# A change to a kernel

A Trainium2 kernel in raw Bass. Each change is traced through the code before it is run; then its result is given, and at the end why.

## The inputs

From the reference program:

~~~python
kernel_name = 'mk_rec_standalone_d1_rec_r8_6376e6'
_drawn_inputs = setup_inputs
def setup_inputs(seed: int=0):
    np.random.seed(seed)
    _w = jnp.asarray
    def _rec_inputs():
        import jax
        import jax.numpy as jnp
        _rk = jax.random.key(seed)
        r_x = -0.00103678 + 1.00048 * jax.random.normal(jax.random.fold_in(_rk, 1), (512, 40, 16), jnp.float32)
        return r_x
    r_x = _rec_inputs()
    def _L0_rec_setup():
        import jax, jax.numpy as jnp
        import numpy as np
        B, M, D = (256, 40, 16)
        LAYERS = [128, 128, 128]
        key = jax.random.key(seed)
        ks = jax.random.split(key, 8)
        s = 0.05
        x = jax.random.normal(ks[0], (B, M, D), jnp.float32)
        w0 = jax.random.normal(ks[1], (128, M * M), jnp.float32) * s
        b0 = jax.random.normal(ks[2], (128,), jnp.float32) * s
        w1 = jax.random.normal(ks[3], (128, 64 * M), jnp.float32) * s
        b1 = jax.random.normal(ks[4], (128,), jnp.float32) * s
        w2 = jax.random.normal(ks[5], (128, 64 * M), jnp.float32) * s
        b2 = jax.random.normal(ks[6], (128,), jnp.float32) * s
        wl = jax.random.normal(ks[7], (1, 64 * 3), jnp.float32) * s
        return {'x': x, 'w0': w0, 'b0': b0, 'w1': w1, 'b1': b1, 'w2': w2, 'b2': b2, 'wl': wl}
    _L0_rec_all = _L0_rec_setup()
    _L0_rec_in = {k: v for k, v in _L0_rec_all.items() if k in ('w0', 'b0', 'w1', 'b1', 'w2', 'b2', 'wl')}
    del _L0_rec_all
    return {'r_x': r_x, 'L0_rec_w0': _L0_rec_in['w0'], 'L0_rec_b0': _L0_rec_in['b0'], 'L0_rec_w1': _L0_rec_in['w1'], 'L0_rec_b1': _L0_rec_in['b1'], 'L0_rec_w2': _L0_rec_in['w2'], 'L0_rec_b2': _L0_rec_in['b2'], 'L0_rec_wl': _L0_rec_in['wl']}
def setup_inputs(seed=0):
    import zlib
    import numpy as np
    out = dict(_drawn_inputs(seed))
    spreads = {}
    factors = {'L0_rec_b2': 8.0}
    for name, (base, spread) in spreads.items():
        noise = np.random.default_rng([zlib.crc32(name.encode()), seed]).standard_normal(out[name].shape)
        drawn = base * np.exp(spread * noise) if base else spread * noise
        out[name] = jnp.asarray(drawn.astype(out[name].dtype))
    for name, factor in factors.items():
        out[name] = (out[name] * factor).astype(out[name].dtype)
    return out
~~~

## The kernel

This version passes the check below.

~~~python
import concourse.bass as bass
from concourse import mybir
from contextlib import ExitStack
B, M, D = 512, 40, 16
N = B * D
O = 128
H = O // 2
CHUNK = 1024
CHUNKS = N // CHUNK
BANK = 512
HALVES = CHUNK // BANK
CB = CHUNK // D
SHIFTS = M // 2 + 1
SPT = 3
T0 = SHIFTS // SPT
P0 = M * SPT
COPIES = 8
XROWS = M + SHIFTS - 1
T1 = M // 2
GT = 4
GROUPS = T1 // GT
ZT = 2
ZSLOTS = 4
I0 = (T0 + ZT - 1) // ZT
I1 = T1 // ZT
GI = GT // ZT
FIRST = I0 + I1
STEP = I0 + 2 * I1
MARK = 4
def cin_kernel(nc, x, x8, w0a, w0b, w1, w2, bias, wl, out):
    fp32 = mybir.dt.float32
    ALU = mybir.AluOpType
    RELU = mybir.ActivationFunctionType.Relu
    AX = mybir.AxisListType.X
    ctx = ExitStack()
    with ctx:
        def sb(name, shape):
            return ctx.enter_context(nc.sbuf_tensor(name, shape, fp32))
        def pb(name, shape):
            return ctx.enter_context(nc.psum_tensor(name, shape, fp32))
        def sem(name):
            return ctx.enter_context(nc.semaphore(name))
        w0a_sb = sb("w0a_sb", [P0, T0, O])
        w0b_sb = sb("w0b_sb", [P0, T0, O])
        w0_sb = sb("w0_sb", [P0, T0, O])
        w1_sb = sb("w1_sb", [128, T1, O])
        w2_sb = sb("w2_sb", [128, T1, H])
        bias_sb = sb("bias_sb", [128, 3])
        wl_sb = sb("wl_sb", [128, 2])
        own = sb("own", [P0, CHUNK])
        shifted = sb("shifted", [P0, T0, CHUNK])
        fields = sb("fields", [128, T1, CHUNK])
        z = sb("z", [128, ZSLOTS, ZT, CHUNK])
        direct01 = sb("direct01", [128, CHUNK])
        direct2 = sb("direct2", [128, BANK])
        feat01 = sb("feat01", [128, B])
        feat2 = sb("feat2", [H, B])
        y_sb = sb("y_sb", [1, B])
        acc0 = pb("acc0", [128, CHUNK])
        acc1 = pb("acc1", [128, CHUNK])
        acc2 = pb("acc2", [128, BANK])
        y_ps = pb("y_ps", [1, B])
        w0_here = sem("w0_here")
        w1_here = sem("w1_here")
        w2_here = sem("w2_here")
        small_here = sem("small_here")
        w0_summed = sem("w0_summed")
        own_here = sem("own_here")
        shifted_here = [sem(f"shifted_here{k}") for k in range(I0)]
        fields_here = [sem(f"fields_here{g}") for g in range(GROUPS)]
        z_made = sem("z_made")
        z_used = sem("z_used")
        acc2_read = sem("acc2_read")
        direct0_out = sem("direct0_out")
        direct1_out = sem("direct1_out")
        prev0_made = sem("prev0_made")
        prev1_made = sem("prev1_made")
        copy_made = sem("copy_made")
        feat01_done = sem("feat01_done")
        feat2_done = sem("feat2_done")
        y_done = sem("y_done")
        y_copied = sem("y_copied")
        y_stored = sem("y_stored")
        def tiles0(k):
            return ZT * k, min(ZT * (k + 1), T0)
        block = ctx.enter_context(nc.Block())
        @block.sync
        def _(sp):
            def load_own(c):
                src = bass.AP(x.tensor, x.offset + c * CHUNK, [[N, M], [0, SPT], [1, CHUNK]])
                sp.dma_start(own[:, :], src).then_inc(own_here, 16)
            def load_shifted(c, k):
                a, b = tiles0(k)
                for t in range(a, b):
                    src = bass.AP(x.tensor, x.offset + SPT * t * N + c * CHUNK, [[N, M], [N, SPT], [1, CHUNK]])
                    sp.dma_start(shifted[:, t, :], src).then_inc(shifted_here[k], 16)
            def load_fields(c, g):
                for j in range(GT * g, GT * (g + 1)):
                    src = bass.AP(x8.tensor, x8.offset + 2 * j * COPIES * N + c * CHUNK,
                                  [[N, 2 * COPIES], [0, H // COPIES], [1, CHUNK]])
                    sp.dma_start(fields[:, j, :], src).then_inc(fields_here[g], 16)
            load_own(0)
            load_shifted(0, 0)
            sp.dma_start(w0a_sb[:], w0a).then_inc(w0_here, 16)
            sp.dma_start(w0b_sb[:], w0b).then_inc(w0_here, 16)
            for k in range(1, I0):
                load_shifted(0, k)
            sp.dma_start(bias_sb[:], bias).then_inc(small_here, 16)
            sp.dma_start(wl_sb[:], wl).then_inc(small_here, 16)
            load_fields(0, 0)
            sp.dma_start(w1_sb[:], w1).then_inc(w1_here, 16)
            for g in range(1, GROUPS):
                load_fields(0, g)
            sp.dma_start(w2_sb[:], w2).then_inc(w2_here, 16)
            sp.wait_ge(z_made, I0)
            load_own(1)
            for k in range(I0):
                load_shifted(1, k)
            def turn(c, shifted_too):
                base = FIRST + STEP * c
                if shifted_too:
                    sp.wait_ge(z_made, base + I0)
                    load_own(c + 2)
                    for k in range(I0):
                        load_shifted(c + 2, k)
                for g in range(GROUPS):
                    sp.wait_ge(z_made, base + I0 + GI * (g + 1))
                    load_fields(c + 1, g)
            with sp.Fori(0, CHUNKS - 2) as c:
                turn(c, True)
            turn(CHUNKS - 2, False)
            sp.wait_ge(y_copied, 1)
            sp.dma_start(out, y_sb[0:1, :]).then_inc(y_stored, 16)
            sp.wait_ge(y_stored, 16)
        @block.vector
        def _(dve):
            def slot_free(n, slot_wait):
                if slot_wait:
                    dve.wait_ge(z_used, n - ZSLOTS + 1)
            def products0(c, n, slot, slot_wait=True):
                for k in range(I0):
                    a, b = tiles0(k)
                    if k == 0:
                        dve.wait_ge(own_here, 16 * (c + 1))
                    dve.wait_ge(shifted_here[k], 16 * (b - a) * (c + 1))
                    slot_free(n + k, slot_wait)
                    nc.vector.tensor_tensor(
                        z[0:P0, (slot + k) % ZSLOTS, 0:b - a, :], shifted[:, a:b, :],
                        own[:, None, :].to_broadcast([P0, b - a, CHUNK]), ALU.mult).then_inc(z_made, 1)
            def products12(n, slot, prev, k):
                slot_free(n + k, True)
                nc.vector.tensor_tensor(
                    z[:, (slot + k) % ZSLOTS, :, :],
                    prev[:, None, :].to_broadcast([128, ZT, CHUNK]),
                    fields[:, ZT * k:ZT * (k + 1), :], ALU.mult).then_inc(z_made, 1)
            def layer1(c, n, slot, sum2):
                dve.wait_ge(prev0_made, c + 1)
                for k in range(I1):
                    if k == MARK and sum2:
                        feature2(c - 1)
                    if k % GI == 0:
                        dve.wait_ge(fields_here[k // GI], 16 * GT * (c + 1))
                    products12(n, slot, acc0, k)
            def layer2(c, n, slot):
                dve.wait_ge(prev1_made, c + 1)
                for k in range(I1):
                    products12(n, slot, acc1, k)
            def feature01(c):
                dve.wait_ge(direct0_out, c + 1)
                dve.wait_ge(direct1_out, c + 1)
                nc.vector.tensor_reduce(feat01[:, bass.ds(c * CB, CB)],
                                        direct01[:, :].rearrange("p (b d) -> p b d", d=D),
                                        AX, ALU.add).then_inc(feat01_done, 1)
            def feature2(c):
                dve.wait_ge(acc2_read, c + 1)
                for i in range(HALVES):
                    nc.vector.tensor_reduce(feat2[:, bass.ds(c * CB + i * (CB // 2), CB // 2)],
                                            direct2[H * i:H * (i + 1), :].rearrange("p (b d) -> p b d", d=D),
                                            AX, ALU.add).then_inc(feat2_done, 1)
            dve.wait_ge(w0_here, 32)
            nc.vector.tensor_tensor(w0_sb[:], w0a_sb[:], w0b_sb[:], ALU.add).then_inc(w0_summed, 1)
            products0(0, 0, 0, slot_wait=False)
            layer1(0, I0, I0 % ZSLOTS, False)
            s = FIRST % ZSLOTS
            with dve.Fori(0, CHUNKS - 1) as c:
                n = FIRST + STEP * c
                products0(c + 1, n, s)
                feature01(c)
                layer2(c, n + I0, s + I0)
                layer1(c + 1, n + I0 + I1, s + I0 + I1, True)
            c = CHUNKS - 1
            feature01(c)
            layer2(c, FIRST + STEP * c, s)
            feature2(c)
            dve.wait_ge(y_done, 1)
            nc.vector.tensor_copy(y_sb[0:1, :], y_ps[0:1, :]).then_inc(y_copied, 1)
        @block.scalar
        def _(act):
            def evacuate(c, used, layer, acc, direct_out, prev_made):
                act.wait_ge(z_used, used)
                nc.scalar.activation(direct01[H * layer:H * (layer + 1), :], acc[H:O, :], RELU,
                                     bias=bias_sb[H:O, layer:layer + 1]).then_inc(direct_out, 1)
                act.wait_ge(direct_out, c + 1)
                nc.scalar.activation(acc[H:O, :], acc[0:H, :], RELU,
                                     bias=bias_sb[0:H, layer:layer + 1]).then_inc(copy_made, 1)
                act.wait_ge(copy_made, 2 * c + layer + 1)
                nc.scalar.activation(acc[0:H, :], acc[0:H, :], RELU,
                                     bias=bias_sb[0:H, layer:layer + 1]).then_inc(prev_made, 1)
            def evacuate2(c, used):
                act.wait_ge(z_used, used)
                nc.scalar.activation(direct2[:, :], acc2[:, :], RELU, bias=bias_sb[:, 2:3]).then_inc(acc2_read, 1)
            act.wait_ge(small_here, 32)
            evacuate(0, I0, 0, acc0, direct0_out, prev0_made)
            evacuate(0, FIRST, 1, acc1, direct1_out, prev1_made)
            with act.Fori(0, CHUNKS - 1) as c:
                n = FIRST + STEP * c
                act.wait_ge(feat01_done, c + 1)
                evacuate(c + 1, n + I0, 0, acc0, direct0_out, prev0_made)
                evacuate2(c, n + I0 + I1)
                evacuate(c + 1, n + STEP, 1, acc1, direct1_out, prev1_made)
            evacuate2(CHUNKS - 1, FIRST + STEP * (CHUNKS - 1) + I1)
        @block.tensor
        def _(pe):
            def layer0(n, slot):
                for k in range(I0):
                    a, b = tiles0(k)
                    pe.wait_ge(z_made, n + k + 1)
                    for t in range(a, b):
                        for h in range(HALVES):
                            last = nc.tensor.matmul(acc0[:, BANK * h:BANK * (h + 1)], w0_sb[:, t, :],
                                                    z[0:P0, (slot + k) % ZSLOTS, t - a, BANK * h:BANK * (h + 1)],
                                                    start=t == 0, stop=t == T0 - 1)
                    last.then_inc(z_used, 1)
            def layer1(n, slot):
                for k in range(I1):
                    pe.wait_ge(z_made, n + k + 1)
                    for t in range(ZT * k, ZT * (k + 1)):
                        for h in range(HALVES):
                            last = nc.tensor.matmul(acc1[:, BANK * h:BANK * (h + 1)], w1_sb[:, t, :],
                                                    z[:, (slot + k) % ZSLOTS, t % ZT, BANK * h:BANK * (h + 1)],
                                                    start=t == 0, stop=t == T1 - 1)
                    last.then_inc(z_used, 1)
            def layer2(n, slot):
                for k in range(I1):
                    pe.wait_ge(z_made, n + k + 1)
                    for t in range(ZT * k, ZT * (k + 1)):
                        for h in range(HALVES):
                            last = nc.tensor.matmul(acc2[H * h:H * (h + 1), :], w2_sb[:, t, :],
                                                    z[:, (slot + k) % ZSLOTS, t % ZT, BANK * h:BANK * (h + 1)],
                                                    start=t == 0, stop=t == T1 - 1)
                    last.then_inc(z_used, 1)
            pe.wait_ge(w0_summed, 1)
            layer0(0, 0)
            pe.wait_ge(w1_here, 16)
            layer1(I0, I0 % ZSLOTS)
            pe.wait_ge(w2_here, 16)
            s = FIRST % ZSLOTS
            with pe.Fori(0, CHUNKS - 1) as c:
                n = FIRST + STEP * c
                layer0(n, s)
                layer2(n + I0, s + I0)
                layer1(n + I0 + I1, s + I0 + I1)
            c = CHUNKS - 1
            layer2(FIRST + STEP * c, s)
            pe.wait_ge(feat01_done, CHUNKS)
            pe.wait_ge(feat2_done, HALVES * CHUNKS)
            nc.tensor.matmul(y_ps[0:1, :], wl_sb[:, 0:1], feat01[:, :], start=True, stop=False)
            nc.tensor.matmul(y_ps[0:1, :], wl_sb[0:H, 1:2], feat2[:, :], start=False, stop=True).then_inc(y_done, 1)
def kernel(r_x, L0_rec_w0, L0_rec_b0, L0_rec_w1, L0_rec_b1, L0_rec_w2, L0_rec_b2, L0_rec_wl):
    import numpy as np
    import concourse.bacc as bacc
    from concourse.bass_utils import run_bass_kernel_spmd
    fp32 = mybir.dt.float32
    xt = np.ascontiguousarray(np.asarray(r_x).transpose(1, 0, 2)).reshape(M, N)
    w0 = np.asarray(L0_rec_w0).reshape(O, M, M)
    m, t, i = np.meshgrid(np.arange(M), np.arange(T0), np.arange(SPT), indexing="ij")
    shift = SPT * t + i
    other = (m + shift) % M
    a = w0[:, m, other].transpose(1, 3, 2, 0)
    b = w0[:, other, m].transpose(1, 3, 2, 0)
    single = ((shift == 0) | (shift == M // 2)).transpose(0, 2, 1)
    b = np.where(single[..., None], np.zeros_like(b), b)
    def rows12(w):
        return np.asarray(w).reshape(O, H, T1, 2).transpose(3, 1, 2, 0).reshape(128, T1, O)
    b0, b1, b2 = (np.asarray(v) for v in (L0_rec_b0, L0_rec_b1, L0_rec_b2))
    wl = np.asarray(L0_rec_wl)[0]
    arrays = {
        "x": np.concatenate([xt, xt], 0)[:XROWS],
        "x8": np.repeat(xt, COPIES, 0),
        "w0a": a.reshape(P0, T0, O),
        "w0b": b.reshape(P0, T0, O),
        "w1": rows12(L0_rec_w1),
        "w2": rows12(L0_rec_w2)[:, :, H:],
        "bias": np.stack([b0, b1, np.concatenate([b2[H:], b2[H:]])], 1),
        "wl": np.stack([wl[:2 * H], np.concatenate([wl[2 * H:], wl[2 * H:]])], 1),
    }
    arrays = {k: np.ascontiguousarray(v) for k, v in arrays.items()}
    nc = bacc.Bacc("TRN2", target_bir_lowering=False, num_devices=1)
    args = [nc.dram_tensor(k, v.shape, fp32, kind="ExternalInput").ap() for k, v in arrays.items()]
    out = nc.dram_tensor("y", (B, 1), fp32, kind="ExternalOutput").ap()
    cin_kernel(nc, *args, out.rearrange("b one -> one b"))
    return run_bass_kernel_spmd(nc, [arrays], core_ids=[0]).results[0]["y"]
~~~

## The check

Each version is built for the chip and then run in the instruction-level simulator with its race detector on. The run must end, and the outputs must be finite and agree with the reference within bounds. A version can fail by a data race, a semaphore race, a deadlock, NaN or inf, wrong values, a read of memory that it has not written, or a refusal by the build. The simulator fills memory that was never written with NaN and refuses most reads of bytes that still belong to an earlier tile.

## Change 1, to the kernel above

~~~diff
--- before.py
+++ after.py
@@ -5,294 +5,432 @@
 N = B * D
 O = 128
 H = O // 2
-CHUNK = 1024
+CHUNK = 512
 CHUNKS = N // CHUNK
-BANK = 512
-HALVES = CHUNK // BANK
+HALF = CHUNK // 2
 CB = CHUNK // D
-SHIFTS = M // 2 + 1
 SPT = 3
-T0 = SHIFTS // SPT
+T0 = (M // 2 + 1) // SPT
 P0 = M * SPT
+STARTS = M + SPT - 1
+T1 = M // 2
+G = 4
+GROUPS = T1 // G
 COPIES = 8
-XROWS = M + SHIFTS - 1
-T1 = M // 2
-GT = 4
-GROUPS = T1 // GT
-ZT = 2
-ZSLOTS = 4
-I0 = (T0 + ZT - 1) // ZT
-I1 = T1 // ZT
-GI = GT // ZT
-FIRST = I0 + I1
-STEP = I0 + 2 * I1
-MARK = 4
-def cin_kernel(nc, x, x8, w0a, w0b, w1, w2, bias, wl, out):
+PAIR = 2
+PAIRS = (T0 + PAIR - 1) // PAIR
+RING = 2
+LOOP_FROM, LOOP_TO = 2, CHUNKS - 2
+def cin_kernel(nc, xs, xf, w0a, w0b, w1, w2, bias, wl, out):
     fp32 = mybir.dt.float32
+    fp32r = mybir.dt.float32r
     ALU = mybir.AluOpType
     RELU = mybir.ActivationFunctionType.Relu
     AX = mybir.AxisListType.X
     ctx = ExitStack()
     with ctx:
-        def sb(name, shape):
-            return ctx.enter_context(nc.sbuf_tensor(name, shape, fp32))
+        def sb(name, shape, dt=fp32):
+            return ctx.enter_context(nc.sbuf_tensor(name, shape, dt))
         def pb(name, shape):
             return ctx.enter_context(nc.psum_tensor(name, shape, fp32))
         def sem(name):
             return ctx.enter_context(nc.semaphore(name))
-        w0a_sb = sb("w0a_sb", [P0, T0, O])
-        w0b_sb = sb("w0b_sb", [P0, T0, O])
         w0_sb = sb("w0_sb", [P0, T0, O])
-        w1_sb = sb("w1_sb", [128, T1, O])
+        w1_hi = sb("w1_hi", [128, T1, O], fp32r)
+        w1_lo = sb("w1_lo", [128, T1, O], fp32r)
         w2_sb = sb("w2_sb", [128, T1, H])
         bias_sb = sb("bias_sb", [128, 3])
-        wl_sb = sb("wl_sb", [128, 2])
+        wl_sb = sb("wl_sb", [128, 3])
         own = sb("own", [P0, CHUNK])
-        shifted = sb("shifted", [P0, T0, CHUNK])
-        fields = sb("fields", [128, T1, CHUNK])
-        z = sb("z", [128, ZSLOTS, ZT, CHUNK])
+        shifted = sb("shifted", [P0, T0 * CHUNK])
+        fields = [sb(f"fields{p}", [128, T1 * CHUNK]) for p in range(2)]
+        z0 = sb("z0", [P0, RING, PAIR * CHUNK])
+        z1 = sb("z1", [128, RING, G * CHUNK])
+        z1_hi = sb("z1_hi", [128, RING, G * CHUNK], fp32r)
+        z1_lo = sb("z1_lo", [128, RING, G * CHUNK], fp32r)
+        z2 = sb("z2", [128, RING, G * CHUNK])
         direct01 = sb("direct01", [128, CHUNK])
-        direct2 = sb("direct2", [128, BANK])
-        feat01 = sb("feat01", [128, B])
+        direct2 = sb("direct2", [128, HALF])
+        feat01 = sb("feat01", [128, B + CB])
         feat2 = sb("feat2", [H, B])
         y_sb = sb("y_sb", [1, B])
+        raw = fields[1][:, 2 * G * CHUNK:]
+        w1_raw = raw[:, 0:T1 * O]
+        w0a_raw = raw[0:P0, T1 * O:(T1 + T0) * O]
+        w0b_raw = raw[0:P0, (T1 + T0) * O:(T1 + 2 * T0) * O]
+        RAW_GROUPS = range(2, GROUPS)
+        own_ps = pb("own_ps", [P0, CHUNK])
         acc0 = pb("acc0", [128, CHUNK])
+        prev0 = pb("prev0", [128, CHUNK])
         acc1 = pb("acc1", [128, CHUNK])
-        acc2 = pb("acc2", [128, BANK])
+        prev1 = pb("prev1", [128, CHUNK])
+        acc2 = pb("acc2", [128, HALF])
         y_ps = pb("y_ps", [1, B])
         w0_here = sem("w0_here")
         w1_here = sem("w1_here")
         w2_here = sem("w2_here")
         small_here = sem("small_here")
         w0_summed = sem("w0_summed")
+        w1_hi_made = sem("w1_hi_made")
+        w1_lo_made = sem("w1_lo_made")
         own_here = sem("own_here")
-        shifted_here = [sem(f"shifted_here{k}") for k in range(I0)]
-        fields_here = [sem(f"fields_here{g}") for g in range(GROUPS)]
-        z_made = sem("z_made")
-        z_used = sem("z_used")
-        acc2_read = sem("acc2_read")
+        own_in_psum = sem("own_in_psum")
+        shifted_here = [sem(f"shifted_here{k}") for k in range(PAIRS)]
+        fields_here = [[sem(f"fields{p}_here{g}") for g in range(GROUPS)] for p in range(2)]
+        z0_made = sem("z0_made")
+        z0_used = sem("z0_used")
+        z1_made = sem("z1_made")
+        z1_hi_made = sem("z1_hi_made")
+        z1_lo_made = sem("z1_lo_made")
+        z1_used = sem("z1_used")
+        z2_made = sem("z2_made")
+        z2_used = sem("z2_used")
         direct0_out = sem("direct0_out")
         direct1_out = sem("direct1_out")
+        direct2_out = sem("direct2_out")
         prev0_made = sem("prev0_made")
         prev1_made = sem("prev1_made")
-        copy_made = sem("copy_made")
+        feat_cleared = sem("feat_cleared")
         feat01_done = sem("feat01_done")
         feat2_done = sem("feat2_done")
         y_done = sem("y_done")
         y_copied = sem("y_copied")
         y_stored = sem("y_stored")
-        def tiles0(k):
-            return ZT * k, min(ZT * (k + 1), T0)
+        def pair(k):
+            return PAIR * k, min(PAIR * (k + 1), T0)
+        def turns(eng, turn, loop_to=LOOP_TO):
+            for c in range(-2, LOOP_FROM):
+                turn(c, c % 2)
+            with eng.Fori(LOOP_FROM, loop_to, 2) as c:
+                turn(c, 0)
+                turn(c + 1, 1)
+            for c in range(loop_to, CHUNKS):
+                turn(c, c % 2)
+        def parts(c):
+            if isinstance(c, int):
+                return c + 2 < CHUNKS, 0 <= c + 1 < CHUNKS, c >= 0
+            return True, True, True
         block = ctx.enter_context(nc.Block())
         @block.sync
         def _(sp):
-            def load_own(c):
-                src = bass.AP(x.tensor, x.offset + c * CHUNK, [[N, M], [0, SPT], [1, CHUNK]])
+            def load_own(q):
+                src = bass.AP(xs.tensor, xs.offset + q * (STARTS * T0 * CHUNK),
+                              [[T0 * CHUNK, M], [0, SPT], [1, CHUNK]])
                 sp.dma_start(own[:, :], src).then_inc(own_here, 16)
-            def load_shifted(c, k):
-                a, b = tiles0(k)
-                for t in range(a, b):
-                    src = bass.AP(x.tensor, x.offset + SPT * t * N + c * CHUNK, [[N, M], [N, SPT], [1, CHUNK]])
-                    sp.dma_start(shifted[:, t, :], src).then_inc(shifted_here[k], 16)
-            def load_fields(c, g):
-                for j in range(GT * g, GT * (g + 1)):
-                    src = bass.AP(x8.tensor, x8.offset + 2 * j * COPIES * N + c * CHUNK,
-                                  [[N, 2 * COPIES], [0, H // COPIES], [1, CHUNK]])
-                    sp.dma_start(fields[:, j, :], src).then_inc(fields_here[g], 16)
+            def load_shifted(q, k):
+                a, b = pair(k)
+                src = bass.AP(xs.tensor, xs.offset + q * (STARTS * T0 * CHUNK) + a * CHUNK,
+                              [[T0 * CHUNK, M], [T0 * CHUNK, SPT], [1, (b - a) * CHUNK]])
+                sp.dma_start(shifted[:, a * CHUNK:b * CHUNK], src).then_inc(shifted_here[k], 16)
+            def load_fields(q, parity, g):
+                src = bass.AP(xf.tensor, xf.offset + (q * GROUPS + g) * (2 * COPIES * G * CHUNK),
+                              [[G * CHUNK, 2 * COPIES], [0, H // COPIES], [1, G * CHUNK]])
+                sp.dma_start(fields[parity][:, g * G * CHUNK:(g + 1) * G * CHUNK],
+                             src).then_inc(fields_here[parity][g], 16)
             load_own(0)
             load_shifted(0, 0)
-            sp.dma_start(w0a_sb[:], w0a).then_inc(w0_here, 16)
-            sp.dma_start(w0b_sb[:], w0b).then_inc(w0_here, 16)
-            for k in range(1, I0):
+            sp.dma_start(w0a_raw, w0a).then_inc(w0_here, 16)
+            sp.dma_start(w0b_raw, w0b).then_inc(w0_here, 16)
+            for k in range(1, PAIRS):
                 load_shifted(0, k)
             sp.dma_start(bias_sb[:], bias).then_inc(small_here, 16)
             sp.dma_start(wl_sb[:], wl).then_inc(small_here, 16)
-            load_fields(0, 0)
-            sp.dma_start(w1_sb[:], w1).then_inc(w1_here, 16)
-            for g in range(1, GROUPS):
-                load_fields(0, g)
-            sp.dma_start(w2_sb[:], w2).then_inc(w2_here, 16)
-            sp.wait_ge(z_made, I0)
-            load_own(1)
-            for k in range(I0):
-                load_shifted(1, k)
-            def turn(c, shifted_too):
-                base = FIRST + STEP * c
-                if shifted_too:
-                    sp.wait_ge(z_made, base + I0)
-                    load_own(c + 2)
-                    for k in range(I0):
-                        load_shifted(c + 2, k)
-                for g in range(GROUPS):
-                    sp.wait_ge(z_made, base + I0 + GI * (g + 1))
-                    load_fields(c + 1, g)
-            with sp.Fori(0, CHUNKS - 2) as c:
-                turn(c, True)
-            turn(CHUNKS - 2, False)
+            load_fields(0, 0, 0)
+            sp.dma_start(w1_raw, w1).then_inc(w1_here, 16)
+            def turn(c, parity):
+                if not isinstance(c, int) or c + 3 < CHUNKS:
+                    sp.wait_ge(own_in_psum, c + 3)
+                    load_own(c + 3)
+                    for k in range(PAIRS):
+                        sp.wait_ge(z0_made, PAIRS * (c + 2) + k + 1)
+                        load_shifted(c + 3, k)
+                if isinstance(c, int) and c == -2:
+                    for g in range(1, GROUPS):
+                        load_fields(0, 0, g)
+                    sp.dma_start(w2_sb[:], w2).then_inc(w2_here, 16)
+                elif isinstance(c, int) and c == -1:
+                    for g in range(GROUPS):
+                        if g == RAW_GROUPS[0]:
+                            sp.wait_ge(w0_summed, 1)
+                            sp.wait_ge(w1_lo_made, 1)
+                        load_fields(1, 1, g)
+                elif not isinstance(c, int) or c + 2 < CHUNKS:
+                    for g in range(GROUPS):
+                        sp.wait_ge(z2_made, GROUPS * c + g + 1)
+                        load_fields(c + 2, parity, g)
+            turns(sp, turn, loop_to=LOOP_TO - 2)
             sp.wait_ge(y_copied, 1)
             sp.dma_start(out, y_sb[0:1, :]).then_inc(y_stored, 16)
             sp.wait_ge(y_stored, 16)
         @block.vector
         def _(dve):
-            def slot_free(n, slot_wait):
-                if slot_wait:
-                    dve.wait_ge(z_used, n - ZSLOTS + 1)
-            def products0(c, n, slot, slot_wait=True):
-                for k in range(I0):
-                    a, b = tiles0(k)
-                    if k == 0:
-                        dve.wait_ge(own_here, 16 * (c + 1))
-                    dve.wait_ge(shifted_here[k], 16 * (b - a) * (c + 1))
-                    slot_free(n + k, slot_wait)
-                    nc.vector.tensor_tensor(
-                        z[0:P0, (slot + k) % ZSLOTS, 0:b - a, :], shifted[:, a:b, :],
-                        own[:, None, :].to_broadcast([P0, b - a, CHUNK]), ALU.mult).then_inc(z_made, 1)
-            def products12(n, slot, prev, k):
-                slot_free(n + k, True)
+            def product0(q, k):
+                a, b = pair(k)
+                if k == 0:
+                    dve.wait_ge(own_in_psum, q + 1)
+                dve.wait_ge(shifted_here[k], 16 * (q + 1))
+                if not isinstance(q, int) or PAIRS * q + k >= RING:
+                    dve.wait_ge(z0_used, PAIRS * q + k - RING + 1)
                 nc.vector.tensor_tensor(
-                    z[:, (slot + k) % ZSLOTS, :, :],
-                    prev[:, None, :].to_broadcast([128, ZT, CHUNK]),
-                    fields[:, ZT * k:ZT * (k + 1), :], ALU.mult).then_inc(z_made, 1)
-            def layer1(c, n, slot, sum2):
-                dve.wait_ge(prev0_made, c + 1)
-                for k in range(I1):
-                    if k == MARK and sum2:
-                        feature2(c - 1)
-                    if k % GI == 0:
-                        dve.wait_ge(fields_here[k // GI], 16 * GT * (c + 1))
-                    products12(n, slot, acc0, k)
-            def layer2(c, n, slot):
-                dve.wait_ge(prev1_made, c + 1)
-                for k in range(I1):
-                    products12(n, slot, acc1, k)
-            def feature01(c):
-                dve.wait_ge(direct0_out, c + 1)
-                dve.wait_ge(direct1_out, c + 1)
-                nc.vector.tensor_reduce(feat01[:, bass.ds(c * CB, CB)],
-                                        direct01[:, :].rearrange("p (b d) -> p b d", d=D),
+                    z0[:, k % RING, 0:(b - a) * CHUNK].rearrange("p (t n) -> p t n", n=CHUNK),
+                    own_ps[:, None, :].to_broadcast([P0, b - a, CHUNK]),
+                    shifted[:, a * CHUNK:b * CHUNK].rearrange("p (t n) -> p t n", n=CHUNK),
+                    ALU.mult).then_inc(z0_made, 1)
+            def product(z, slot, prev, parity, g):
+                return nc.vector.tensor_tensor(
+                    z[:, slot, :].rearrange("p (t n) -> p t n", n=CHUNK),
+                    prev[:, None, :].to_broadcast([128, G, CHUNK]),
+                    fields[parity][:, g * G * CHUNK:(g + 1) * G * CHUNK].rearrange("p (t n) -> p t n", n=CHUNK),
+                    ALU.mult)
+            def product1(q, parity, g):
+                if g == 0:
+                    dve.wait_ge(prev0_made, q + 1)
+                dve.wait_ge(fields_here[parity][g], 8 * (q - parity) + 16)
+                if not isinstance(q, int) or GROUPS * q + g >= RING:
+                    dve.wait_ge(z1_lo_made, GROUPS * q + g - RING + 1)
+                product(z1, (GROUPS * parity + g) % RING, prev0, parity, g).then_inc(z1_made, 1)
+            def product2(q, parity, g):
+                if g == 0:
+                    dve.wait_ge(prev1_made, q + 1)
+                if not isinstance(q, int) or GROUPS * q + g >= RING:
+                    dve.wait_ge(z2_used, GROUPS * q + g - RING + 1)
+                product(z2, (GROUPS * parity + g) % RING, prev1, parity, g).then_inc(z2_made, 1)
+            def sum01(c, rows=slice(0, 128)):
+                if rows.start == 0:
+                    dve.wait_ge(direct0_out, c + 2)
+                if rows.stop == 128:
+                    dve.wait_ge(direct1_out, c + 1)
+                nc.vector.tensor_reduce(feat01[rows, bass.ds((c + 1) * CB, CB)],
+                                        direct01[rows, :].rearrange("p (b d) -> p b d", d=D),
                                         AX, ALU.add).then_inc(feat01_done, 1)
-            def feature2(c):
-                dve.wait_ge(acc2_read, c + 1)
-                for i in range(HALVES):
-                    nc.vector.tensor_reduce(feat2[:, bass.ds(c * CB + i * (CB // 2), CB // 2)],
+            def sum2(q):
+                dve.wait_ge(direct2_out, q + 1)
+                for i in range(2):
+                    nc.vector.tensor_reduce(feat2[:, bass.ds(q * CB + i * (CB // 2), CB // 2)],
                                             direct2[H * i:H * (i + 1), :].rearrange("p (b d) -> p b d", d=D),
                                             AX, ALU.add).then_inc(feat2_done, 1)
+            def turn(c, parity):
+                layer0, layer1, layer2 = parts(c)
+                def p0(k):
+                    if layer0:
+                        product0(c + 2, k)
+                def p1(g):
+                    if layer1:
+                        product1(c + 1, 1 - parity, g)
+                def p2(g):
+                    if layer2:
+                        product2(c, parity, g)
+                p1(0)
+                p0(0)
+                p0(1)
+                p1(1)
+                p0(2)
+                p0(3)
+                p2(0)
+                p1(2)
+                if not isinstance(c, int) or 0 <= c < CHUNKS - 1:
+                    sum01(c)
+                elif c == -1:
+                    sum01(c, slice(0, H))
+                elif c == CHUNKS - 1:
+                    sum01(c, slice(H, 128))
+                p2(1)
+                p1(3)
+                if not isinstance(c, int) or c >= 1:
+                    sum2(c - 1)
+                p2(2)
+                p1(4)
+                p2(3)
+                p2(4)
             dve.wait_ge(w0_here, 32)
-            nc.vector.tensor_tensor(w0_sb[:], w0a_sb[:], w0b_sb[:], ALU.add).then_inc(w0_summed, 1)
-            products0(0, 0, 0, slot_wait=False)
-            layer1(0, I0, I0 % ZSLOTS, False)
-            s = FIRST % ZSLOTS
-            with dve.Fori(0, CHUNKS - 1) as c:
-                n = FIRST + STEP * c
-                products0(c + 1, n, s)
-                feature01(c)
-                layer2(c, n + I0, s + I0)
-                layer1(c + 1, n + I0 + I1, s + I0 + I1, True)
-            c = CHUNKS - 1
-            feature01(c)
-            layer2(c, FIRST + STEP * c, s)
-            feature2(c)
+            nc.vector.tensor_tensor(w0_sb[:], w0a_raw.rearrange("p (t o) -> p t o", o=O),
+                                    w0b_raw.rearrange("p (t o) -> p t o", o=O), ALU.add).then_inc(w0_summed, 1)
+            nc.vector.memset(feat01[H:128, 0:CB], 0.0).then_inc(feat_cleared, 1)
+            nc.vector.memset(feat01[0:H, B:B + CB], 0.0).then_inc(feat_cleared, 1)
+            turns(dve, turn)
+            sum2(CHUNKS - 1)
             dve.wait_ge(y_done, 1)
             nc.vector.tensor_copy(y_sb[0:1, :], y_ps[0:1, :]).then_inc(y_copied, 1)
+        @block.gpsimd
+        def _(pool):
+            pool.wait_ge(w1_hi_made, 1)
+            nc.gpsimd.tensor_tensor(w1_lo[:].rearrange("p t o -> p (t o)"), w1_raw,
+                                    w1_hi[:].rearrange("p t o -> p (t o)").bitcast(fp32),
+                                    ALU.subtract).then_inc(w1_lo_made, 1)
+            def turn(c, parity):
+                if not parts(c)[1]:
+                    return
+                for g in range(GROUPS):
+                    n = GROUPS * (c + 1) + g
+                    slot = (GROUPS * (1 - parity) + g) % RING
+                    pool.wait_ge(z1_hi_made, n + 1)
+                    if not isinstance(c, int) or n >= RING:
+                        pool.wait_ge(z1_used, n - RING + 1)
+                    nc.gpsimd.tensor_tensor(z1_lo[:, slot, :], z1[:, slot, :], z1_hi[:, slot, :].bitcast(fp32),
+                                            ALU.subtract).then_inc(z1_lo_made, 1)
+            turns(pool, turn)
         @block.scalar
         def _(act):
-            def evacuate(c, used, layer, acc, direct_out, prev_made):
-                act.wait_ge(z_used, used)
+            def split(q, parity, g):
+                n = GROUPS * q + g
+                slot = (GROUPS * parity + g) % RING
+                act.wait_ge(z1_made, n + 1)
+                if not isinstance(q, int) or n >= RING:
+                    act.wait_ge(z1_used, n - RING + 1)
+                nc.scalar.copy(z1_hi[:, slot, :], z1[:, slot, :]).then_inc(z1_hi_made, 1)
+            def own_to_psum(q):
+                act.wait_ge(own_here, 16 * (q + 1))
+                if not isinstance(q, int) or q >= 1:
+                    act.wait_ge(z0_made, PAIRS * q)
+                nc.scalar.copy(own_ps[:, :], own[:, :]).then_inc(own_in_psum, 1)
+            def evacuate(layer, acc, prev, direct_out, prev_made):
                 nc.scalar.activation(direct01[H * layer:H * (layer + 1), :], acc[H:O, :], RELU,
                                      bias=bias_sb[H:O, layer:layer + 1]).then_inc(direct_out, 1)
-                act.wait_ge(direct_out, c + 1)
-                nc.scalar.activation(acc[H:O, :], acc[0:H, :], RELU,
-                                     bias=bias_sb[0:H, layer:layer + 1]).then_inc(copy_made, 1)
-                act.wait_ge(copy_made, 2 * c + layer + 1)
-                nc.scalar.activation(acc[0:H, :], acc[0:H, :], RELU,
+                nc.scalar.activation(prev[0:H, :], acc[0:H, :], RELU, bias=bias_sb[0:H, layer:layer + 1])
+                nc.scalar.activation(prev[H:O, :], acc[0:H, :], RELU,
                                      bias=bias_sb[0:H, layer:layer + 1]).then_inc(prev_made, 1)
-            def evacuate2(c, used):
-                act.wait_ge(z_used, used)
-                nc.scalar.activation(direct2[:, :], acc2[:, :], RELU, bias=bias_sb[:, 2:3]).then_inc(acc2_read, 1)
-            act.wait_ge(small_here, 32)
-            evacuate(0, I0, 0, acc0, direct0_out, prev0_made)
-            evacuate(0, FIRST, 1, acc1, direct1_out, prev1_made)
-            with act.Fori(0, CHUNKS - 1) as c:
-                n = FIRST + STEP * c
-                act.wait_ge(feat01_done, c + 1)
-                evacuate(c + 1, n + I0, 0, acc0, direct0_out, prev0_made)
-                evacuate2(c, n + I0 + I1)
-                evacuate(c + 1, n + STEP, 1, acc1, direct1_out, prev1_made)
-            evacuate2(CHUNKS - 1, FIRST + STEP * (CHUNKS - 1) + I1)
+            def evacuate0(q):
+                act.wait_ge(z0_used, PAIRS * (q + 1))
+                if not isinstance(q, int) or q >= 1:
+                    act.wait_ge(feat01_done, q)
+                    act.wait_ge(z1_made, GROUPS * q)
+                evacuate(0, acc0, prev0, direct0_out, prev0_made)
+            def evacuate1(q):
+                act.wait_ge(z1_used, GROUPS * (q + 1))
+                if not isinstance(q, int) or q >= 1:
+                    act.wait_ge(z2_made, GROUPS * q)
+                    act.wait_ge(feat01_done, q + 1)
+                evacuate(1, acc1, prev1, direct1_out, prev1_made)
+            def evacuate2(q):
+                act.wait_ge(z2_used, GROUPS * (q + 1))
+                if not isinstance(q, int) or q >= 1:
+                    act.wait_ge(feat2_done, 2 * q)
+                nc.scalar.activation(direct2[:, :], acc2[:, :], RELU, bias=bias_sb[:, 2:3]).then_inc(direct2_out, 1)
+            def turn(c, parity):
+                layer0, layer1, layer2 = parts(c)
+                if layer0:
+                    own_to_psum(c + 2)
+                if isinstance(c, int) and c == -2:
+                    act.wait_ge(w1_here, 16)
+                    nc.scalar.copy(w1_hi[:].rearrange("p t o -> p (t o)"), w1_raw).then_inc(w1_hi_made, 1)
+                    act.wait_ge(small_here, 32)
+                if layer1:
+                    split(c + 1, 1 - parity, 0)
+                if layer2:
+                    evacuate1(c)
+                if not isinstance(c, int) or c >= 1:
+                    evacuate2(c - 1)
+                if layer1:
+                    for g in range(1, GROUPS):
+                        split(c + 1, 1 - parity, g)
+                if layer0:
+                    evacuate0(c + 2)
+            turns(act, turn)
+            evacuate2(CHUNKS - 1)
         @block.tensor
         def _(pe):
-            def layer0(n, slot):
-                for k in range(I0):
-                    a, b = tiles0(k)
-                    pe.wait_ge(z_made, n + k + 1)
-                    for t in range(a, b):
-                        for h in range(HALVES):
-                            last = nc.tensor.matmul(acc0[:, BANK * h:BANK * (h + 1)], w0_sb[:, t, :],
-                                                    z[0:P0, (slot + k) % ZSLOTS, t - a, BANK * h:BANK * (h + 1)],
-                                                    start=t == 0, stop=t == T0 - 1)
-                    last.then_inc(z_used, 1)
-            def layer1(n, slot):
-                for k in range(I1):
-                    pe.wait_ge(z_made, n + k + 1)
-                    for t in range(ZT * k, ZT * (k + 1)):
-                        for h in range(HALVES):
-                            last = nc.tensor.matmul(acc1[:, BANK * h:BANK * (h + 1)], w1_sb[:, t, :],
-                                                    z[:, (slot + k) % ZSLOTS, t % ZT, BANK * h:BANK * (h + 1)],
-                                                    start=t == 0, stop=t == T1 - 1)
-                    last.then_inc(z_used, 1)
-            def layer2(n, slot):
-                for k in range(I1):
-                    pe.wait_ge(z_made, n + k + 1)
-                    for t in range(ZT * k, ZT * (k + 1)):
-                        for h in range(HALVES):
-                            last = nc.tensor.matmul(acc2[H * h:H * (h + 1), :], w2_sb[:, t, :],
-                                                    z[:, (slot + k) % ZSLOTS, t % ZT, BANK * h:BANK * (h + 1)],
-                                                    start=t == 0, stop=t == T1 - 1)
-                    last.then_inc(z_used, 1)
+            def sums0(q, k):
+                a, b = pair(k)
+                if k == 0 and (not isinstance(q, int) or q >= 1):
+                    pe.wait_ge(prev0_made, q)
+                pe.wait_ge(z0_made, PAIRS * q + k + 1)
+                for t in range(a, b):
+                    last = nc.tensor.matmul(acc0[:, :], w0_sb[:, t, :],
+                                            z0[:, k % RING, (t - a) * CHUNK:(t - a + 1) * CHUNK],
+                                            start=t == 0, stop=t == T0 - 1)
+                last.then_inc(z0_used, 1)
+            def sums1(q, parity, g):
+                slot = (GROUPS * parity + g) % RING
+                if g == 0 and (not isinstance(q, int) or q >= 1):
+                    pe.wait_ge(prev1_made, q)
+                pe.wait_ge(z1_lo_made, GROUPS * q + g + 1)
+                for t in range(G):
+                    at = slice(t * CHUNK, (t + 1) * CHUNK)
+                    j = G * g + t
+                    nc.tensor.matmul(acc1[:, :], w1_hi[:, j, :], z1_hi[:, slot, at], start=j == 0, stop=False)
+                    nc.tensor.matmul(acc1[:, :], w1_hi[:, j, :], z1_lo[:, slot, at], start=False, stop=False)
+                    last = nc.tensor.matmul(acc1[:, :], w1_lo[:, j, :], z1_hi[:, slot, at],
+                                            start=False, stop=j == T1 - 1)
+                last.then_inc(z1_used, 1)
+            def sums2(q, parity, g):
+                slot = (GROUPS * parity + g) % RING
+                if g == 0 and (not isinstance(q, int) or q >= 1):
+                    pe.wait_ge(direct2_out, q)
+                pe.wait_ge(z2_made, GROUPS * q + g + 1)
+                for t in range(G):
+                    j = G * g + t
+                    for h in range(2):
+                        at = t * CHUNK + h * HALF
+                        last = nc.tensor.matmul(acc2[H * h:H * (h + 1), :], w2_sb[:, j, :],
+                                                z2[:, slot, at:at + HALF], start=j == 0, stop=j == T1 - 1)
+                last.then_inc(z2_used, 1)
+            def turn(c, parity):
+                layer0, layer1, layer2 = parts(c)
+                if isinstance(c, int) and c == 0:
+                    pe.wait_ge(w2_here, 16)
+                def s0(k):
+                    if layer0:
+                        sums0(c + 2, k)
+                def s1(g):
+                    if layer1:
+                        sums1(c + 1, 1 - parity, g)
+                def s2(g):
+                    if layer2:
+                        sums2(c, parity, g)
+                s0(0)
+                s0(1)
+                s1(0)
+                s0(2)
+                s0(3)
+                s1(1)
+                s2(0)
+                s2(1)
+                s1(2)
+                s2(2)
+                s1(3)
+                s2(3)
+                s1(4)
+                s2(4)
             pe.wait_ge(w0_summed, 1)
-            layer0(0, 0)
-            pe.wait_ge(w1_here, 16)
-            layer1(I0, I0 % ZSLOTS)
-            pe.wait_ge(w2_here, 16)
-            s = FIRST % ZSLOTS
-            with pe.Fori(0, CHUNKS - 1) as c:
-                n = FIRST + STEP * c
-                layer0(n, s)
-                layer2(n + I0, s + I0)
-                layer1(n + I0 + I1, s + I0 + I1)
-            c = CHUNKS - 1
-            layer2(FIRST + STEP * c, s)
-            pe.wait_ge(feat01_done, CHUNKS)
-            pe.wait_ge(feat2_done, HALVES * CHUNKS)
-            nc.tensor.matmul(y_ps[0:1, :], wl_sb[:, 0:1], feat01[:, :], start=True, stop=False)
-            nc.tensor.matmul(y_ps[0:1, :], wl_sb[0:H, 1:2], feat2[:, :], start=False, stop=True).then_inc(y_done, 1)
+            turns(pe, turn)
+            pe.wait_ge(small_here, 32)
+            pe.wait_ge(feat_cleared, 2)
+            pe.wait_ge(feat01_done, CHUNKS + 1)
+            pe.wait_ge(feat2_done, 2 * CHUNKS)
+            nc.tensor.matmul(y_ps[0:1, :], wl_sb[:, 0:1], feat01[:, 0:B], start=True, stop=False)
+            nc.tensor.matmul(y_ps[0:1, :], wl_sb[:, 1:2], feat01[:, CB:B + CB], start=False, stop=False)
+            nc.tensor.matmul(y_ps[0:1, :], wl_sb[0:H, 2:3], feat2[:, :], start=False, stop=True).then_inc(y_done, 1)
 def kernel(r_x, L0_rec_w0, L0_rec_b0, L0_rec_w1, L0_rec_b1, L0_rec_w2, L0_rec_b2, L0_rec_wl):
     import numpy as np
     import concourse.bacc as bacc
     from concourse.bass_utils import run_bass_kernel_spmd
     fp32 = mybir.dt.float32
-    xt = np.ascontiguousarray(np.asarray(r_x).transpose(1, 0, 2)).reshape(M, N)
+    xt = np.asarray(r_x).transpose(1, 0, 2).reshape(M, CHUNKS, CHUNK)
+    start, tile = np.arange(STARTS)[:, None], np.arange(T0)[None, :]
+    xs = xt[(start + SPT * tile) % M].transpose(2, 0, 1, 3)
+    xf = xt.reshape(GROUPS, G, 2, CHUNKS, CHUNK).transpose(3, 0, 2, 1, 4)
+    xf = np.repeat(xf[:, :, :, None], COPIES, 3)
     w0 = np.asarray(L0_rec_w0).reshape(O, M, M)
-    m, t, i = np.meshgrid(np.arange(M), np.arange(T0), np.arange(SPT), indexing="ij")
+    m, i, t = np.meshgrid(np.arange(M), np.arange(SPT), np.arange(T0), indexing="ij")
     shift = SPT * t + i
     other = (m + shift) % M
-    a = w0[:, m, other].transpose(1, 3, 2, 0)
-    b = w0[:, other, m].transpose(1, 3, 2, 0)
-    single = ((shift == 0) | (shift == M // 2)).transpose(0, 2, 1)
-    b = np.where(single[..., None], np.zeros_like(b), b)
+    a = w0[:, m, other].transpose(1, 2, 3, 0)
+    b = w0[:, other, m].transpose(1, 2, 3, 0)
+    b = np.where(((shift == 0) | (shift == M // 2))[..., None], np.zeros_like(b), b)
     def rows12(w):
         return np.asarray(w).reshape(O, H, T1, 2).transpose(3, 1, 2, 0).reshape(128, T1, O)
     b0, b1, b2 = (np.asarray(v) for v in (L0_rec_b0, L0_rec_b1, L0_rec_b2))
-    wl = np.asarray(L0_rec_wl)[0]
+    l0, l1, l2 = np.asarray(L0_rec_wl)[0].reshape(3, H)
+    none = np.zeros_like(l0)
     arrays = {
-        "x": np.concatenate([xt, xt], 0)[:XROWS],
-        "x8": np.repeat(xt, COPIES, 0),
-        "w0a": a.reshape(P0, T0, O),
-        "w0b": b.reshape(P0, T0, O),
-        "w1": rows12(L0_rec_w1),
+        "xs": xs,
+        "xf": xf,
+        "w0a": a.reshape(P0, T0 * O),
+        "w0b": b.reshape(P0, T0 * O),
+        "w1": rows12(L0_rec_w1).reshape(128, T1 * O),
         "w2": rows12(L0_rec_w2)[:, :, H:],
         "bias": np.stack([b0, b1, np.concatenate([b2[H:], b2[H:]])], 1),
-        "wl": np.stack([wl[:2 * H], np.concatenate([wl[2 * H:], wl[2 * H:]])], 1),
+        "wl": np.stack([np.concatenate(v) for v in ([l0, none], [none, l1], [l2, none])], 1),
     }
     arrays = {k: np.ascontiguousarray(v) for k, v in arrays.items()}
     nc = bacc.Bacc("TRN2", target_bir_lowering=False, num_devices=1)
~~~

### Trace

1. Hunks in order.
 - Constants: CHUNK 512, CHUNKS 16, CB 32, T0 7, PAIRS 4, GROUPS 5, RING 2.
 - Tensors: w1 becomes fp32r w1_hi/w1_lo; two fields buffers; rings z0, z1, z1_hi, z1_lo, z2; feat01 widened by CB; raw weights live in the tail of fields[1]; new own_ps, prev0, prev1.
 - Semaphores are split per ring; `turns` and `parts` skew the layers by one chunk.
 - SP: one DMA per pair or group. DVE: new interleave, sum01 and two memsets. Pool: low-part subtraction. ACT: split, own_to_psum, evacuations. PE: three matmuls per w1 tile.
 - Host: xs, xf, weight layouts, and wl with three columns.

2. SBUF space, in bytes per partition.
 - Weights: w0 3584, w1_hi and w1_lo 20480, w2 5120, bias and wl 24, giving 29208.
 - own 2048 and shifted 14336 give 45592. Fields 81920 give 127512. z0 8192 gives 135704. Four rings of 16384 give 201240.
 - direct01 2048, direct2 1024, feat01 2176, feat2 2048 and y_sb 2048 give 210584.
 - The Trainium skill's SBUF page leaves about 208 KiB, so about 2,200 bytes remain. It fits, tightly.

3. PSUM. Five 2 KiB tensors, acc2 at 1 KiB and y_ps at 2 KiB make 13 KiB. Would y_ps straddle a bank after the half-bank acc2? If packed byte by byte it would start at 11264 and cross 12288. With bank-aligned placement there are seven banks. The allocator's rule is not in the printed lines, so this stays a residual risk.

4. Raw weights. `raw = fields[1][:, 2 * G * CHUNK:]` is 6144 wide. w1 takes 0:2560, w0a 2560:3456 and w0b 3456:4352. Groups 0 and 1 lie outside it. At c=-1, before group 2, SP waits for w0_summed and w1_lo_made. Pool's subtraction first waits for w1_hi_made, so ACT's read of w1_raw is covered too. All readers are finished before the overwrite.

5. Trip counts. `turns` runs -2..1, then Fori 2,4,..,12 with c and c+1, then 14 and 15. SP loops 2..11, then 12..15. Layer 0 handles q=c+2 up to 15 in turn 13; layer 1 q=c+1 up to 15 in turn 14; layer 2 up to 15 in turn 15. SP loads own(15) at c=12 and fields(15) at c=13. No chunk is lost or doubled.

6. z0 ring. The index 4q+k has slot k%2. DVE waits for z0_used 4q+k-1. For q=1, k=2 that is 5, met by PE's s0(0) of turn -1, whose own wait is prev0_made 1 from evacuate0(0). k=3 asks 6, met by s0(1). PE issues both before s1(0), so there is no cycle.

7. z1 chain, n=5q+g, slot (5*parity+g)%2. Product n waits for z1_lo_made n-1, so Pool has read z1 of n-2, and Pool itself waited for the ACT split. Split n waits for z1_used n-1; PE's use waited for z1_lo_made, so Pool's read of z1_hi is also past. Pool applies the same z1_used wait before z1_lo. Could the Q7 cores mix old data? Each input is fetched after a completion wait on another engine, and no Pool instruction reads an earlier Pool output.

8. Does turn 0 deadlock? DVE p1(0), n=5: prev0_made 2 comes from evacuate0(1), and lo_made 4 from turn -1. p0(0) needs own_in_psum 3; ACT does it first, after own_here 48, loaded by SP in turn -1. p2(0) needs prev1_made 1; evacuate1(0) needs z1_used 5 from turn -1. p2(2) needs z2_used 1; s2(0) follows s1(1), whose product precedes it. p1(4), n=9, needs lo_made 8, hence z1_used 6, given by s1(0). p2(4) needs z2_used 3; s2(2) follows s1(2), needing lo_made 8, already available. The turn drains.

9. A middle turn, c=4. ACT evacuate1(4) waits for z2_made 20 (product2 of chunk 3) and feat01_done 5, meaning sum01 through 3. evacuate2(3) waits for feat2_done 6, the three earlier sum2 calls. evacuate0(6) waits for feat01_done 6, reached by sum01(4) in this turn, and z1_made 30, reached by p1(4). DVE never waits for evacuate0(6) in this turn. PE's sums0(6) waits for prev0_made 6, sums1(5) for prev1_made 5 and sums2(4) for direct2_out 4, so each accumulator has been read before `start`.

10. evacuate writes prev[0:H] without an increment. The later prev[H:O] carries it on the same ACT queue, which the Trainium skill's PSUM page calls strict FIFO. Neither activation reads the other's output. DVE's prev0_made wait therefore stands on in-order ACT work.

11. DMA reuse. load_own(c+3) waits for own_in_psum c+3; shifted waits for z0_made 4(c+2)+k+1; fields(c+2) waits for z2_made 5c+g+1, after the earlier product1 on the same DVE queue. Each repeated semaphore has one DMA in flight: fields_here waits `8 * (q - parity) + 16`, i.e. 16, 16, 32, 32 for q=0..3. Partial counts from two transfers cannot mix.

12. Features. sum01(-1) writes rows 0:H, cols 0:32; 0..14 write all rows at (c+1)*32; 15 writes rows H:128 at 512:544. The memsets fill the two missing corners. That gives 17 increments = CHUNKS + 1. Columns [l0,none] with 0:B and [none,l1] with CB:B+CB realign layer 1. feat2 reaches 32.

13. Values. xs at start m+i, tile t is field m+i+3t; the weights have order (m,i,t), matching partition 3m+i. xf gives field 8g+2t+r at row r*64+h, tile 4g+t, as rows12 does. hi·hi + hi·lo + lo·hi drops only lo·lo. Group starts are j==0 only, and acc2's halves occupy different quadrants.

14. Operand legality. Each DVE product has one PSUM input (own_ps or prev) and one SBUF input, avoiding the two-PSUM-input case. Pool uses SBUF only. Both sides of the fp32r matmuls are fp32r tensors written as fp32r by ACT or Pool, and N is 512. PE's first sums1 sees w1_lo through z1_lo_made, later on Pool than w1_lo.

15. Weighing. No ordering or value fault was found. The riskiest new access is fields[1] overwriting the raw weights, closed by `sp.wait_ge(w1_lo_made, 1)` with w0_summed. What remains is a build refusal over y_ps placement or fp32r rules. The forecast is a pass.

Verdict before the run: it passes the check (chance of passing: 80 in 100).

### Result

The version passed the check.

## Why change 1 passed

A near version deadlocked:

~~~text
DeadlockException: Deadlock detected!
simulate(): machine quiescent with 40 timeline(s) still parked — deadlock:
  core 0 I-1130: parked on SemWait { wait: SyncWait { sync_type: semaphore, id: 128, ant_name: Some("z1_used"), wait_mode: sem_ge_imm, wait_value: Some(80), wait_reg: None }, receive_overhead_ns: 4 }
  core 0 I-1889: parked on SemWait { wait: SyncWait { sync_type: semaphore, id: 127, ant_name: Some("z1_lo_made"), wait_mode: sem_ge_imm, wait_value: Some(81), wait_reg: None }, receive_overhead_ns: 29 }
~~~

From that version to this one:

~~~diff
--- before.py
+++ after.py
@@ -188,5 +188,5 @@
                 dve.wait_ge(fields_here[parity][g], 8 * (q - parity) + 16)
                 if not isinstance(q, int) or GROUPS * q + g >= RING:
-                    dve.wait_ge(z1_lo_made, GROUPS * q + g - RING + 2)
+                    dve.wait_ge(z1_lo_made, GROUPS * q + g - RING + 1)
                 product(z1, (GROUPS * parity + g) % RING, prev0, parity, g).then_inc(z1_made, 1)
             def product2(q, parity, g):
@@ -344,5 +344,5 @@
                 if g == 0 and (not isinstance(q, int) or q >= 1):
                     pe.wait_ge(prev1_made, q)
-                pe.wait_ge(z1_lo_made, GROUPS * q + g + 2)
+                pe.wait_ge(z1_lo_made, GROUPS * q + g + 1)
                 for t in range(G):
                     at = slice(t * CHUNK, (t + 1) * CHUNK)
~~~

The delicate place is the count on `z1_lo_made`, which ties Pool, DVE and PE together. Pool increments it once per group of layer 1: 16 chunks × 5 groups = 80, plus the separate `w1_lo_made`. With `n = GROUPS * q + g`, the kept line `pe.wait_ge(z1_lo_made, GROUPS * q + g + 1)` asks for exactly group n. Its last value, at q=15 and g=4, is 80, which Pool reaches.

The near version asked for `+ 2`. Every group but the last could still be met, since of PE's `z1_used` count Pool's group n+1 needs only n. At the last group PE asks for 81, which nothing supplies. The message shows this: one timeline is parked on `z1_lo_made` at 81, and another on `z1_used` at 80, the value of `act.wait_ge(z1_used, GROUPS * (q + 1))` for q=15. PE's group 79 never issues, so that count stays at 79 and chunk 15's layer-1 evacuation never starts.

The DVE line differed too. There `+ 2` asks for n, at most 79, which is reachable. By the code it only delays the product; that edit alone was not run. The rule, from the code and the message, is that a wait must not exceed the total its producer ever gives.

The trace in hindsight. The forecast was right. Steps 5 and 7 carry most of it: the trip counts give 80 groups, and the ring waits n-1 are right. The PE threshold on `z1_lo_made` was never counted to its last value: step 7 says only "PE's use waited for z1_lo_made", and step 8 uses 8 for group 7, which agrees with n+1. The end value 80 was not set against Pool's total. Step 3 rested on an unseen allocator rule. The pass settles that the build accepts the `y_ps` placement, the SBUF total of 210584 bytes and the fp32r operands. It also settles that the detector accepts step 10's single increment; on the chip that is not run.

To carry over. When a change gives each ring its own counting semaphore under skewed loops, compute every wait's value at the last trip and compare it with the total increments its producer makes; a wait one too high can run cleanly until the final group.
